# A change to a kernel

A Trainium2 kernel in Tile for eight cores. Each change is traced through the code before it is run; then its result is given, and at the end why.

## The inputs

From the reference program:

~~~python
kernel_name = 'mk_seq_postln_d1_jaxref_r4_feef26'
_drawn_inputs = setup_float32
def setup_float32(seed: int=0):
    np.random.seed(seed)
    _w = jnp.asarray
    def _L0_attn_setup():
        import jax, jax.numpy as jnp
        import numpy as np
        B, N, C = (8, 1024, 256)
        key = jax.random.key(0)
        k1, k2, k3 = jax.random.split(key, 3)
        x = jax.random.normal(k1, (B, N, C), dtype=jnp.float32)
        w_qkv = jax.random.normal(k2, (3 * C, C), dtype=jnp.float32) * C ** (-0.5)
        w_conv1 = jax.random.normal(k3, (C,), dtype=jnp.float32) * C ** (-0.5)
        return {'x': x, 'w_qkv': w_qkv, 'w_conv1': w_conv1}
    _L0_attn_in = _L0_attn_setup()
    def _L0_ffn_setup():
        import jax, jax.numpy as jnp
        import numpy as np
        D = 256
        H = 192
        E = 8
        K = 2
        NS = 2
        ROUTE_SCALE = 1.0
        def _gated_mlp(x, w1, w2):
            h = x @ w1.T
            y, g = jnp.split(h, 2, axis=-1)
            return y * jax.nn.silu(g) @ w2.T
        key = jax.random.key(0)
        ks = jax.random.split(key, 6)
        s = 0.02
        return {'x': jax.random.normal(ks[0], (2, 256, D), jnp.float32), 'gate_w': jax.random.normal(ks[1], (E, D), jnp.float32) * s, 'W1': jax.random.normal(ks[2], (E, 2 * H, D), jnp.float32) * s, 'W2': jax.random.normal(ks[3], (E, D, H), jnp.float32) * s, 'Ws1': jax.random.normal(ks[4], (2 * NS * H, D), jnp.float32) * s, 'Ws2': jax.random.normal(ks[5], (D, NS * H), jnp.float32) * s}
    _L0_ffn_in = _L0_ffn_setup()
    _d = {'L0_attn_x': _L0_attn_in['x'], 'L0_attn_w_qkv': _L0_attn_in['w_qkv'], 'L0_attn_w_conv1': _L0_attn_in['w_conv1'], 'L0_ffn_gate_w': _L0_ffn_in['gate_w'], 'L0_ffn_W1': _L0_ffn_in['W1'], 'L0_ffn_W2': _L0_ffn_in['W2'], 'L0_ffn_Ws1': _L0_ffn_in['Ws1'], 'L0_ffn_Ws2': _L0_ffn_in['Ws2']}
    _x0 = _d['L0_attn_x']
    _d['L0_attn_x'] = jax.random.normal(jax.random.fold_in(jax.random.key(0), 1), (2, 2048, 256), dtype=_x0.dtype)
    del _x0
    return _d
def setup_float32(seed=0):
    import zlib
    import numpy as np
    out = dict(_drawn_inputs(seed))
    spreads = {}
    factors = {'L0_ffn_gate_w': 8.0,
     'L0_ffn_W1': 8.0,
     'L0_ffn_W2': 8.0,
     'L0_ffn_Ws1': 2.875,
     'L0_ffn_Ws2': 2.794}
    for name, (base, spread) in spreads.items():
        noise = np.random.default_rng([zlib.crc32(name.encode()), seed]).standard_normal(out[name].shape)
        drawn = base * np.exp(spread * noise) if base else spread * noise
        out[name] = jnp.asarray(drawn.astype(out[name].dtype))
    for name, factor in factors.items():
        out[name] = (out[name] * factor).astype(out[name].dtype)
    return out
def setup_inputs():
    return {k: jnp.asarray(v).astype(jnp.bfloat16) for k, v in setup_float32(0).items()}
~~~

## The kernel

This version passes the check below.

~~~python
import ml_dtypes
import numpy as np
import concourse.tile as tile
from concourse import mybir
import concourse.bass as bass
import concourse.bass_isa as bass_isa
F32 = mybir.dt.float32
BF = mybir.dt.bfloat16
AF = mybir.ActivationFunctionType
ALU = mybir.AluOpType
AX = mybir.AxisListType
def input_shard_spec():
    return {
        "L0_attn_x": ("core_a", ("core_b", "hbm"), None),
        "L0_ffn_W1": (("core_a", "core_b"), None, "hbm"),
        "L0_ffn_W2": (("core_a", "core_b"), "hbm", None),
    }
def kernel(tc, ins, outs):
    nc = tc.nc
    x = ins["L0_attn_x"][:, :, :]
    wqkv = ins["L0_attn_w_qkv"][:, :]
    wc1 = ins["L0_attn_w_conv1"][:]
    gw = ins["L0_ffn_gate_w"]
    W1 = ins["L0_ffn_W1"]
    W2 = ins["L0_ffn_W2"]
    Ws1 = ins["L0_ffn_Ws1"][:, :]
    Ws2 = ins["L0_ffn_Ws2"][:, :]
    out = outs[0][:, :, :]
    NB = -1.0e30
    EPS = 1e-5
    tblnp = np.zeros((8, 16, 16), np.float32)
    selbnp = np.zeros((8, 16, 128), ml_dtypes.bfloat16)
    for c in range(8):
        for r in range(16):
            selbnp[c, r, :] = 1.0 if (r // 8) == (c // 4) else 0.0
            tblnp[c, r, 8 + r // 2] = 1.0
            for q in range(8):
                tblnp[c, r, q] = 0.0 if (q // 4) == (c // 4) else NB
    tbl_d = nc.inline_tensor(tblnp, name="own_sel_table")
    selb_d = nc.inline_tensor(selbnp, name="own_selb_table")
    selnp = np.zeros((8, 4, 128), ml_dtypes.bfloat16)
    for p in range(4):
        selnp[2 * p, p, :64] = 1.0
        selnp[2 * p + 1, p, 64:] = 1.0
    selp_d = nc.inline_tensor(selnp, name="own_selp_table")
    id_d = nc.inline_tensor(np.eye(128).astype(ml_dtypes.bfloat16), name="own_ident")
    from contextlib import ExitStack
    es = ExitStack()
    with es:
        cst = es.enter_context(tc.tile_pool(name="cst", bufs=1))
        wk = es.enter_context(tc.tile_pool(name="wk", bufs=4))
        pbig = es.enter_context(tc.tile_pool(name="pbig", bufs=4, space=bass.MemoryType.PSUM))
        pz = es.enter_context(tc.tile_pool(name="pz", bufs=1, space=bass.MemoryType.PSUM))
        psm = es.enter_context(tc.tile_pool(name="psm", bufs=2, space=bass.MemoryType.PSUM))
        x_sb = cst.tile([128, 4, 256], BF, name="x_sb")
        wq = cst.tile([128, 6, 256], BF, name="wq")
        wqv = wqkv.rearrange("(k p) d -> p k d", p=128)
        cw = cst.tile([128, 2], BF, name="cw")
        nc.scalar.dma_start(out=cw[:], in_=wc1.rearrange("(p k) -> p k", k=2))
        nc.sync.dma_start(out=x_sb[:], in_=x.flatten().rearrange("(p i d) -> p i d", p=128, i=4))
        nc.scalar.dma_start(out=wq[:, 0:2, :], in_=wqkv[0:256, :].rearrange("(p k) d -> p k d", k=2))
        ident = cst.tile([128, 128], BF, name="ident")
        nc.sync.dma_start(out=ident[:], in_=id_d[:, :])
        nc.sync.dma_start(out=wq[:, 2:6, :], in_=wqv[:, 2:6, :])
        w1n = cst.tile([128, 2, 384], BF, name="w1n")
        for e in range(2):
            nc.sync.dma_start(out=w1n[64 * e:64 * e + 64, :, :], in_=W1[e, :, :].rearrange("(s p j) d -> p s (j d)", s=2, p=64))
        w2n = cst.tile([128, 2, 192], BF, name="w2n")
        nc.sync.dma_start(out=w2n[:], in_=W2[:, :, :].rearrange("e p h -> p e h"))
        ws1n = cst.tile([128, 2, 768], BF, name="ws1n")
        nc.sync.dma_start(out=ws1n[:], in_=Ws1.rearrange("(s p j) d -> p s (j d)", s=2, p=128))
        gwn = cst.tile([8, 256], BF, name="gwn")
        nc.sync.dma_start(out=gwn[:], in_=gw[:, :])
        selp = cst.tile([8, 4, 128], BF, name="selp")
        nc.sync.dma_start(out=selp[:], in_=selp_d[:, :, :])
        ws2n = cst.tile([128, 2, 384], BF, name="ws2n")
        nc.sync.dma_start(out=ws2n[:], in_=Ws2.rearrange("(k p) h -> p k h", p=128))
        nc.scalar.preload_act_table_set("natural_log_exp_and_others")
        recv1 = cst.tile([16, 2, 256], BF, name="recv1")
        w1all = cst.tile([128, 8, 768], BF, name="w1all")
        w2all = cst.tile([128, 8, 384], BF, name="w2all")
        recvm = cst.tile([16, 8, 1], F32, name="recvm")
        recva = cst.tile([16, 2, 257], BF, name="recva")
        every = cst.tile([128, 8, 4, 256], BF, name="every")
        cc = es.enter_context(tc.collective(
            replica_groups=[list(range(8))],
            shared_outs=[recv1[:], recvm[:], recva[:], every[:], w1all[:], w2all[:]], sems=10))
        ET = mybir.EngineType
        es.enter_context(tc.manual_schedule(engines={ET.PE, ET.Activation, ET.DVE, ET.Pool}))
        ones = cst.tile([128, 512], BF, name="ones")
        nc.vector.memset(ones[:], 1.0)
        nhalf = cst.tile([128, 1], F32, name="nhalf")
        nc.vector.memset(nhalf[:], -0.5)
        dum = cst.tile([128, 1], F32, name="dum")
        nc.gpsimd.partition_all_reduce(dum[:], nhalf[:], 128, bass_isa.ReduceOp.max)
        pid = nc.gpsimd.partition_id()
        tbl = cst.tile([16, 16], F32, name="tbl")
        nc.gpsimd.dma_start(out=tbl[:], in_=tbl_d[:, :, :][bass.ds(pid, 1), :, :].rearrange("o r f -> (o r) f"))
        selb = cst.tile([16, 128], BF, name="selb")
        nc.gpsimd.dma_start(out=selb[:], in_=selb_d[:, :, :][bass.ds(pid, 1), :, :].rearrange("o r f -> (o r) f"))
        warm = pz.tile([128, 512], F32, name="z1")
        for i in range(5):
            nc.tensor.matmul(warm[:], lhsT=ones[:, 0:128], rhs=ones[:], start=True, stop=True)
        def evac(dst, src, eng):
            if eng == "v":
                nc.vector.tensor_copy(dst, src)
            else:
                nc.scalar.copy(dst, src)
        def transposes(dst, blocks, eng):
            n = len(blocks)
            pt = pbig.tile([128, n, 128], BF, name="big")
            for i, b in enumerate(blocks):
                nc.tensor.transpose(pt[:, i, :b.shape[0]], b, ident[:b.shape[0], :b.shape[0]])
            evac(dst, pt[:], eng)
        xT = cst.tile([128, 2, 512], BF, name="xT")
        xc = cst.tile([128, 4, 256], BF, name="xc")
        xcT = cst.tile([128, 2, 512], BF, name="xcT")
        wkT = cst.tile([128, 2, 2, 128], BF, name="wkT")
        wvT = cst.tile([128, 2, 2, 128], BF, name="wvT")
        gwT = cst.tile([128, 2, 8], BF, name="gwT")
        ws1T = cst.tile([128, 2, 768], BF, name="ws1T")
        ws2T = cst.tile([128, 2, 384], BF, name="ws2T")
        w1m = cst.tile([128, 768], BF, name="w1m")
        w2m = cst.tile([128, 384], BF, name="w2m")
        def w1b(p, k, j, s):
            c = (3 * s + j) * 128
            return ws1T[:, k, c:c + 128] if p == 4 else w1all[:, 2 * p + k, c:c + 128]
        def w2b(p, j):
            c = 128 * j
            return ws2T[:, :, c:c + 128] if p == 4 else w2all[:, 2 * p:2 * p + 2, c:c + 128]
        yq = cst.tile([128, 15, 512], BF, name="yq")
        order = [4, 0, 1, 2, 3]
        def u_xT(k, eng):
            transposes(xT[:, k, :].rearrange("p (b c) -> p b c", c=128), [x_sb[:, i, 128 * k:128 * k + 128] for i in range(4)], eng)
        def u_xcT(k, eng):
            transposes(xcT[:, k, :].rearrange("p (b c) -> p b c", c=128), [xc[:, i, 128 * k:128 * k + 128] for i in range(4)], eng)
        def u_wq(dst, off, eng):
            transposes(dst[:].rearrange("p a b c -> p (a b) c"),
                       [wq[:, off + kc, 128 * kd:128 * kd + 128] for kd in range(2) for kc in range(2)], eng)
        def u_ws1(kd, eng):
            transposes(ws1T[:, kd, :].rearrange("p (b q) -> p b q", q=128),
                       [ws1n[:, s, 256 * j + 128 * kd:256 * j + 128 * kd + 128] for s in range(2) for j in range(3)], eng)
        def u_ws2(eng):
            transposes(ws2T[:].rearrange("p k (j d) -> p (k j) d", j=3),
                       [ws2n[:, kd, :].rearrange("p (q j) -> p q j", j=3)[:, :, j] for kd in range(2) for j in range(3)], eng)
        def u_w1(s, eng):
            transposes(w1m[:, 384 * s:384 * s + 384].rearrange("p (b q) -> p b q", q=128),
                       [w1n[:, s, 128 * j:128 * j + 128] for j in range(3)], eng)
        def u_w2(eng):
            transposes(w2m[:].rearrange("p (j d) -> p j d", j=3),
                       [w2n[:].rearrange("p e (q j) -> p e q j", j=3)[:, :, :, j] for j in range(3)], eng)
        def u_y(n, eng):
            p, j = order[n // 3], n % 3
            yp = pbig.tile([128, 512], F32, name="big")
            for k in range(2):
                nc.tensor.matmul(yp[:], lhsT=w1b(p, k, j, 0), rhs=xcT[:, k, :], start=(k == 0), stop=(k == 1))
            evac(yq[:, n, :], yp[:], eng)
        sumg = cst.tile([128, 8], F32, name="sumg")
        nmean = cst.tile([128, 4], F32, name="nmean")
        mv1 = cst.tile([128, 4, 2], F32, name="mv1")
        xg = cst.tile([128, 4, 8], F32, name="xg")
        wvm = cst.tile([128, 2, 2], BF, name="wvm")
        def u_gw():
            gps = pbig.tile([128, 2, 8], BF, name="big")
            for k in range(2):
                nc.tensor.transpose(gps[:, k, :], gwn[:, 128 * k:128 * k + 128], ident[:8, :8])
            nc.vector.tensor_copy(gwT[:], gps[:])
        def u_xg():
            xg_ps = pbig.tile([128, 5, 8], F32, name="big")
            for i in range(4):
                for k in range(2):
                    nc.tensor.matmul(xg_ps[:, i, :], lhsT=xT[:, k, 128 * i:128 * i + 128], rhs=gwT[:, k, :], start=(k == 0), stop=(k == 1))
            for k in range(2):
                nc.tensor.matmul(xg_ps[:, 4, :], lhsT=ones[:, 0:128], rhs=gwT[:, k, :], start=(k == 0), stop=(k == 1))
            nc.vector.tensor_copy(sumg[:], xg_ps[:, 4, :])
            for i in range(4):
                nc.vector.scalar_tensor_tensor(out=xg[:, i, :], in0=sumg[:], scalar=nmean[:, i:i + 1], in1=xg_ps[:, i, :],
                                               op0=ALU.mult, op1=ALU.add)
        ws = cst.tile([128, 2], F32, name="wvs")
        def u_wv():
            pt = pbig.tile([128, 2, 2, 128], BF, name="big")
            for kd in range(2):
                for kc in range(2):
                    nc.tensor.transpose(pt[:, kd, kc, :], wq[:, 4 + kc, 128 * kd:128 * kd + 128], ident[:])
            for kd in range(2):
                nc.scalar.activation(wvT[:, kd, :, :], pt[:, kd, :, :], AF.Copy, accum_out=ws[:, kd:kd + 1])
        def u_wvm():
            nc.vector.tensor_scalar(wvm[:, :, 0:1], ws[:].unsqueeze(2), 1.0 / 256.0, None, op0=ALU.mult)
            nc.vector.scalar_tensor_tensor(out=wvm[:, :, 1:2], in0=ws[:].unsqueeze(2), scalar=1.0 / 256.0, in1=wvm[:, :, 0:1],
                                           op0=ALU.mult, op1=ALU.subtract)
        units = []
        def add(f, *a):
            units.append((f, a))
        for n in range(15):
            add(u_y, n, "a")
            if n == 1:
                add(u_ws2, "a")
        def fill(n):
            for _ in range(n):
                if units:
                    f, a = units.pop(0)
                    f(*a)
        ub = psm.tile([128, 256], F32, name="sm")
        for k in range(2):
            nc.tensor.matmul(ub[:], lhsT=cw[:, k:k + 1].to_broadcast([128, 128]), rhs=wq[:, k, :], start=(k == 0), stop=(k == 1))
        agent = cst.tile([128, 4], F32, name="agent")
        scr = cst.tile([128, 4, 256], F32, name="scr")
        scrx = cst.tile([128, 4, 256], BF, name="scrx")
        st1 = cst.tile([128, 4, 6], F32, name="st1")
        vxe = cst.tile([128, 4], F32, name="vxe")
        for i in range(4):
            nc.vector.tensor_tensor_reduce(out=scr[:, i, :], in0=x_sb[:, i, :], in1=ub[:], scale=1.0 / 16.0, scalar=0.0,
                                           op0=ALU.mult, op1=ALU.add, accum_out=agent[:, i:i + 1])
        xsum = cst.tile([128, 4], F32, name="xsum")
        for i in range(4):
            nc.scalar.activation(scrx[:, i, :], x_sb[:, i, :], AF.Copy, accum_out=xsum[:, i:i + 1])
        u_xT(0, "a")
        u_xT(1, "a")
        u_wq(wkT, 2, "a")
        agb = cst.tile([128, 4, 2], BF, name="agb")
        nc.vector.tensor_copy(agb[:, :, 0:1], agent[:].unsqueeze(2))
        nc.vector.tensor_tensor(out=agb[:, :, 1:2], in0=agent[:].unsqueeze(2), in1=agb[:, :, 0:1], op=ALU.subtract)
        scol_ps = psm.tile([128, 2], F32, name="sm")
        for k in range(2):
            for h in range(2):
                for i in range(4):
                    nc.tensor.matmul(scol_ps[:, k:k + 1], lhsT=x_sb[:, i, 128 * k:128 * k + 128], rhs=agb[:, i, h:h + 1],
                                     start=(i == 0 and h == 0), stop=(i == 3 and h == 1))
        u_w1(0, "a")
        nc.vector.tensor_scalar(nmean[:], xsum[:], -1.0 / 256.0, None, op0=ALU.mult)
        def f_xc(i):
            nc.vector.tensor_scalar(xc[:, i, :], x_sb[:, i, :], nmean[:, i:i + 1], None, op0=ALU.add)
        f_xc(0)
        f_xc(1)
        scol = cst.tile([128, 2, 2], BF, name="scol")
        nc.vector.tensor_copy(scol[:, :, 0:1], scol_ps[:].unsqueeze(2))
        nc.vector.tensor_tensor(out=scol[:, :, 1:2], in0=scol_ps[:].unsqueeze(2), in1=scol[:, :, 0:1], op=ALU.subtract)
        f_xc(2)
        klp = psm.tile([2, 256], F32, name="sm")
        for k in range(2):
            nc.tensor.matmul(klp[:], lhsT=scol[:, k, :], rhs=wkT[:, k, :, :].rearrange("p a b -> p (a b)"), start=(k == 0), stop=(k == 1))
        kl_sb = cst.tile([2, 2, 256], BF, name="kl_sb")
        nc.vector.tensor_copy(kl_sb[:, 0, :], klp[:])
        nc.vector.tensor_tensor(out=kl_sb[:, 1, :], in0=klp[:], in1=kl_sb[:, 0, :], op=ALU.subtract)
        inc1 = cc.remote_dma_broadcast_einops(recv1[:], kl_sb[:], remote_sem=cc.sems[0], repeat="R p h f -> S (R p) h f")
        cc.wait_inc(cc.sems[0], inc1, acquire=[recv1[:]])
        u_w1(1, "a")
        u_w2("a")
        for g in range(2):
            sl = slice(384 * g, 384 * g + 384)
            incw = cc.remote_dma_broadcast_einops(w1all[:, :, sl], w1m[:, sl], remote_sem=cc.sems[(7, 9)[g]], repeat="R p f -> S p R f")
            cc.wait_inc(cc.sems[(7, 9)[g]], incw, acquire=[w1all[:, :, sl]])
        incw2 = cc.remote_dma_broadcast_einops(w2all[:], w2m[:], remote_sem=cc.sems[8], repeat="R p f -> S p R f")
        cc.wait_inc(cc.sems[8], incw2, acquire=[w2all[:]])
        f_xc(3)
        u_ws1(0, "v")
        u_xcT(0, "v")
        u_xcT(1, "v")
        u_ws1(1, "v")
        u_wv()
        u_gw()
        fill(1)
        kl = psm.tile([128, 256], F32, name="sm")
        for h in range(2):
            nc.tensor.matmul(kl[:], lhsT=selb[:], rhs=recv1[:, h, :], start=(h == 0), stop=(h == 1))
        klc = pz.tile([128, 2], F32, name="z0")
        for k in range(2):
            for h in range(2):
                nc.tensor.matmul(klc[:, k:k + 1], lhsT=recv1[:, h, 128 * k:128 * k + 128], rhs=selb[:, 0:1], start=(h == 0), stop=(h == 1))
        nkm = cst.tile([128, 1], F32, name="nkm")
        nc.vector.tensor_reduce(out=nkm[:], in_=kl[:], axis=AX.X, op=ALU.max, negate=True)
        ecol = cst.tile([128, 2], F32, name="ecol")
        nc.scalar.activation(ecol[:], klc[:], AF.Exp, bias=nkm[:], scale=1.0)
        eb = cst.tile([128, 256], F32, name="eb")
        esum = cst.tile([128, 1], F32, name="esum")
        nc.scalar.activation(eb[:], kl[:], AF.Exp, bias=nkm[:], scale=1.0, accum_out=esum[:])
        ecb = cst.tile([128, 2, 2], BF, name="ecb")
        nc.vector.tensor_copy(ecb[:, :, 0:1], ecol[:].unsqueeze(2))
        nc.vector.tensor_tensor(out=ecb[:, :, 1:2], in0=ecol[:].unsqueeze(2), in1=ecb[:, :, 0:1], op=ALU.subtract)
        fill(1)
        u_wvm()
        kh = [(k, h) for k in range(2) for h in range(2)]
        b_ps = psm.tile([128, 2], F32, name="sm")
        for kd in range(2):
            for n, (k, h) in enumerate(kh):
                nc.tensor.matmul(b_ps[:, kd:kd + 1], lhsT=wq[:, 4 + k, 128 * kd:128 * kd + 128], rhs=ecb[:, k, h:h + 1], start=(n == 0), stop=(n == 3))
        bb = cst.tile([128, 2, 2], BF, name="bb")
        nc.vector.tensor_copy(bb[:, :, 0:1], b_ps[:].unsqueeze(2))
        nc.vector.tensor_tensor(out=bb[:, :, 1:2], in0=b_ps[:].unsqueeze(2), in1=bb[:, :, 0:1], op=ALU.subtract)
        rin = cst.tile([128, 1], F32, name="rin")
        nc.vector.reciprocal(rin[:], esum[:])
        for i in range(2):
            nc.vector.bn_stats(st1[:, i, :], x_sb[:, i, :])
        fill(1)
        l_ps = psm.tile([128, 4], F32, name="sm")
        for i in range(4):
            for n, (k, h) in enumerate(kh):
                nc.tensor.matmul(l_ps[:, i:i + 1], lhsT=xT[:, k, 128 * i:128 * i + 128], rhs=bb[:, k, h:h + 1], start=(n == 0), stop=(n == 3))
        lm = cst.tile([128, 1], F32, name="lm")
        nc.vector.tensor_reduce(out=lm[:], in_=l_ps[:], axis=AX.X, op=ALU.max)
        gm = cst.tile([128, 1], F32, name="gm")
        nc.gpsimd.partition_all_reduce(gm[:], lm[:], 128, bass_isa.ReduceOp.max)
        nlm = cst.tile([128, 1], F32, name="nlm")
        nc.vector.tensor_scalar(nlm[:], gm[:], rin[:], -1.0, op0=ALU.mult, op1=ALU.mult)
        pf = cst.tile([128, 4], F32, name="pf")
        nc.scalar.activation(pf[:], l_ps[:], AF.Exp, bias=nlm[:], scale=rin[:])
        pc = cst.tile([128, 4, 2], BF, name="pc")
        nc.vector.tensor_copy(pc[:, :, 0:1], pf[:].unsqueeze(2))
        nc.vector.tensor_tensor(out=pc[:, :, 1:2], in0=pf[:].unsqueeze(2), in1=pc[:, :, 0:1], op=ALU.subtract)
        incm = cc.remote_dma_broadcast_einops(recvm[:], nlm[0:16, :], remote_sem=cc.sems[1], repeat="R p f -> S p R f")
        cc.wait_inc(cc.sems[1], incm, acquire=[recvm[:]])
        u_xg()
        for i in range(2, 4):
            nc.vector.bn_stats(st1[:, i, :], x_sb[:, i, :])
        fill(3)
        yps = psm.tile([2, 257], F32, name="sm")
        for i in range(4):
            nc.tensor.matmul(yps[:, 0:256], lhsT=pc[:, i, :], rhs=x_sb[:, i, :], start=(i == 0), stop=(i == 3))
        for i in range(4):
            nc.tensor.matmul(yps[:, 256:257], lhsT=pc[:, i, :], rhs=ones[:, 0:1], start=(i == 0), stop=(i == 3))
        avs = cst.tile([2, 2, 257], BF, name="avs")
        nc.vector.tensor_copy(avs[:, 0, :], yps[:])
        nc.vector.tensor_tensor(out=avs[:, 1, :], in0=yps[:], in1=avs[:, 0, :], op=ALU.subtract)
        inca = cc.remote_dma_broadcast_einops(recva[:], avs[:], remote_sem=cc.sems[2], repeat="R p h f -> S (R p) h f")
        cc.wait_inc(cc.sems[2], inca, acquire=[recva[:]])
        fill(2)
        mm = cst.tile([16, 8], F32, name="mm")
        nc.vector.scalar_tensor_tensor(out=mm[:], in0=recvm[:].rearrange("p r o -> p (r o)"), scalar=-1.0, in1=tbl[:, 0:8], op0=ALU.mult, op1=ALU.add)
        nM = cst.tile([16, 1], F32, name="nM")
        nc.vector.tensor_reduce(out=nM[:], in_=mm[:], axis=AX.X, op=ALU.max, negate=True)
        wall = cst.tile([16, 8], F32, name="wall")
        nc.scalar.activation(wall[:], mm[:], AF.Exp, bias=nM[:], scale=1.0)
        wown = cst.tile([16, 1], F32, name="wown")
        scr8 = cst.tile([16, 8], F32, name="scr8")
        nc.vector.tensor_tensor_reduce(out=scr8[:], in0=wall[:], in1=tbl[:, 8:16], scale=1.0, scalar=0.0,
                                       op0=ALU.mult, op1=ALU.add, accum_out=wown[:])
        wob = cst.tile([16, 2], BF, name="wob")
        nc.vector.tensor_copy(wob[:, 0:1], wown[:])
        nc.vector.tensor_tensor(out=wob[:, 1:2], in0=wown[:], in1=wob[:, 0:1], op=ALU.subtract)
        for i in range(4):
            nc.vector.bn_aggr(mv1[:, i, :], st1[:, i, :])
        nc.vector.tensor_scalar(vxe[:].unsqueeze(2), mv1[:, :, 1:2], EPS, None, op0=ALU.add)
        fill(3)
        yc_ps = psm.tile([128, 3], F32, name="sm")
        wr = ((0, 0), (0, 1), (1, 0))
        for n, (a, h) in enumerate(wr):
            nc.tensor.matmul(yc_ps[:, 2:3], lhsT=wob[:, a:a + 1].to_broadcast([16, 128]), rhs=recva[:, h, 256:257], start=(n == 0), stop=(n == 2))
        for k in range(2):
            for n, (a, h) in enumerate(wr):
                nc.tensor.matmul(yc_ps[:, k:k + 1], lhsT=recva[:, h, 128 * k:128 * k + 128], rhs=wob[:, a:a + 1], start=(n == 0), stop=(n == 2))
        rtot = cst.tile([128, 1], F32, name="rtot")
        nc.vector.reciprocal(rtot[:], yc_ps[:, 2:3])
        yb = cst.tile([128, 2, 2], BF, name="yb")
        nc.vector.tensor_scalar(yb[:, :, 0:1], yc_ps[:, 0:2].unsqueeze(2), rtot[:], None, op0=ALU.mult)
        nc.vector.scalar_tensor_tensor(out=yb[:, :, 1:2], in0=yc_ps[:, 0:2].unsqueeze(2), scalar=rtot[:], in1=yb[:, :, 0:1],
                                       op0=ALU.mult, op1=ALU.subtract)
        fill(1)
        ac_ps = psm.tile([128, 4], F32, name="sm")
        av_ps = pz.tile([128, 256], F32, name="z1")
        km = [(k, h, m) for k in range(2) for h, m in ((0, 0), (0, 1), (1, 0))]
        for n, (k, h, m) in enumerate(km):
            nc.tensor.matmul(ac_ps[:, 2:3], lhsT=yb[:, k, h:h + 1].to_broadcast([128, 128]), rhs=wvm[:, k, m:m + 1], start=(n == 0), stop=(n == 5))
        for c in range(2):
            for n, (k, h) in enumerate(kh):
                nc.tensor.matmul(ac_ps[:, c:c + 1], lhsT=wvT[:, k, c, :], rhs=yb[:, k, h:h + 1], start=(n == 0), stop=(n == 3))
        for n, (k, h) in enumerate(kh):
            nc.tensor.matmul(av_ps[:], lhsT=yb[:, k, h:h + 1].to_broadcast([128, 128]),
                             rhs=wvT[:, k, :, :].rearrange("p a b -> p (a b)"), start=(n == 0), stop=(n == 3))
        amean = cst.tile([128, 1], F32, name="amean")
        nc.vector.tensor_copy(amean[:], ac_ps[:, 2:3])
        avcol = cst.tile([128, 2], F32, name="avcol")
        nc.vector.tensor_scalar(avcol[:], ac_ps[:, 0:2], amean[:], None, op0=ALU.subtract)
        avcb = cst.tile([128, 2, 2], BF, name="avcb")
        nc.vector.tensor_copy(avcb[:, :, 0:1], avcol[:].unsqueeze(2))
        nc.vector.tensor_tensor(out=avcb[:, :, 1:2], in0=avcol[:].unsqueeze(2), in1=avcb[:, :, 0:1], op=ALU.subtract)
        sta = cst.tile([128, 6], F32, name="sta")
        nc.vector.bn_stats(sta[:], av_ps[:])
        mva = cst.tile([128, 2], F32, name="mva")
        nc.vector.bn_aggr(mva[:], sta[:])
        avhl = cst.tile([128, 2, 256], BF, name="avhl")
        nc.scalar.copy(avhl[:, 0, :], av_ps[:])
        q_ps = psm.tile([128, 12], F32, name="sm")
        for i in range(4):
            for n, (k, h) in enumerate(kh):
                nc.tensor.matmul(q_ps[:, i:i + 1], lhsT=xT[:, k, 128 * i:128 * i + 128], rhs=avcb[:, k, h:h + 1], start=(n == 0), stop=(n == 3))
        for n, (k, h) in enumerate(kh):
            nc.tensor.matmul(q_ps[:, 4:12], lhsT=avcb[:, k, h:h + 1].to_broadcast([128, 128]), rhs=gwT[:, k, :], start=(n == 0), stop=(n == 3))
        var = cst.tile([128, 4], F32, name="var")
        nc.vector.scalar_tensor_tensor(out=var[:], in0=q_ps[:, 0:4], scalar=2.0 / 256.0, in1=vxe[:], op0=ALU.mult, op1=ALU.add)
        lnv = cst.tile([128, 4], F32, name="lnv")
        nc.scalar.activation(lnv[:], var[:], AF.Ln, bias=mva[:, 1:2], scale=1.0)
        R = cst.tile([128, 4], F32, name="R")
        nc.scalar.activation(R[:], lnv[:], AF.Exp, scale=-0.5)
        xga = cst.tile([128, 4, 8], F32, name="xga")
        m8 = cst.tile([128, 4, 8], F32, name="m8")
        df = cst.tile([128, 4, 8], F32, name="df")
        dfr = cst.tile([128, 4, 8], F32, name="dfr")
        msk = cst.tile([128, 4, 8], F32, name="msk")
        nc.vector.tensor_tensor(out=xga[:], in0=xg[:], in1=q_ps[:, 4:12].unsqueeze(1).to_broadcast([128, 4, 8]), op=ALU.add)
        for i in range(4):
            nc.vector.max(out=m8[:, i, :], in_=xga[:, i, :])
        nc.vector.tensor_tensor(out=df[:], in0=xga[:], in1=m8[:, :, 0:1].to_broadcast([128, 4, 8]), op=ALU.subtract)
        nc.vector.tensor_tensor(out=msk[:], in0=xga[:], in1=m8[:, :, 1:2].to_broadcast([128, 4, 8]), op=ALU.is_ge)
        cy_ps = psm.tile([128, 15], F32, name="sm")
        def f_cy(n0, n1):
            for n in range(n0, n1):
                p, j = order[n // 3], n % 3
                for m, (k, h) in enumerate(kh):
                    nc.tensor.matmul(cy_ps[:, n:n + 1], lhsT=w1b(p, k, j, 0), rhs=avcb[:, k, h:h + 1], start=(m == 0), stop=(m == 3))
        fill(2)
        f_cy(0, 9)
        dg = cst.tile([128, 4, 128], BF, name="dg")
        for i in range(4):
            if i % 2:
                nc.scalar.activation(dg[:, i, :], ident[:], AF.Copy, scale=R[:, i:i + 1])
            else:
                nc.vector.tensor_scalar(dg[:, i, :], ident[:], R[:, i:i + 1], None, op0=ALU.mult)
        rb_ps = psm.tile([128, 512], F32, name="sm")
        nc.tensor.matmul(rb_ps[:], lhsT=ones[:, 0:128], rhs=dg[:].rearrange("p i t -> p (i t)"), start=True, stop=True)
        nc.vector.tensor_tensor(out=dfr[:], in0=df[:], in1=R[:].unsqueeze(2).to_broadcast([128, 4, 8]), op=ALU.mult)
        ex = cst.tile([128, 4, 8], F32, name="ex")
        nc.scalar.activation(ex[:], dfr[:], AF.Exp)
        nc.vector.tensor_tensor(out=avhl[:, 1, :], in0=av_ps[:], in1=avhl[:, 0, :], op=ALU.subtract)
        cy = cst.tile([128, 15], F32, name="cy")
        fill(100)
        f_cy(9, 15)
        Wball = cst.tile([128, 5, 512], BF, name="Wball")
        x1T = cst.tile([128, 2, 512], BF, name="x1T")
        ADDY = (11, 12, 13, 14)
        def x1half(h):
            rb = Wball[:, 0, :] if h else rb_ps
            for k in range(2):
                nc.vector.scalar_tensor_tensor(out=x1T[:, k, 256 * h:256 * h + 256], in0=xcT[:, k, 256 * h:256 * h + 256],
                                               scalar=avcol[:, k:k + 1], in1=rb[:, 256 * h:256 * h + 256], op0=ALU.add, op1=ALU.mult)
        x1half(0)
        nc.scalar.copy(Wball[:, 0, :], rb_ps[:])
        def yadd(*ns):
            for n in ns:
                nc.scalar.activation(yq[:, n, :], yq[:, n, :], AF.Identity, bias=cy[:, n:n + 1], scale=1.0)
        zp = [pz.tile([128, 2, 256], F32, name=f"z{h}") for h in range(2)]
        sw_t = {}
        a_t = {}
        gp_t = {}
        def f_g(h, ns):
            gp = pbig.tile([128, 2, 256], F32, name="big")
            for m, n in enumerate(ns):
                p, j = order[n // 3], n % 3
                for k in range(2):
                    nc.tensor.matmul(gp[:, m, :], lhsT=w1b(p, k, j, 1), rhs=x1T[:, k, 256 * h:256 * h + 256], start=(k == 0), stop=(k == 1))
            s = wk.tile([128, 2, 256], BF, name="s")
            L = len(ns)
            nc.scalar.activation(s[:, :L, :], gp[:, :L, :], AF.Silu)
            gp_t[h, ns] = s
        def f_a(h, ns, eng):
            s = gp_t[h, ns]
            L = len(ns)
            sw = wk.tile([128, 2, 256], BF, name="sw")
            w0, w1 = ns[0] // 3, ns[-1] // 3
            wb = Wball[:, w0:w1 + 1, 256 * h:256 * h + 256]
            if w0 == w1 and L == 2:
                wb = wb.to_broadcast([128, 2, 256])
            e = nc.gpsimd if eng == "p" else nc.vector
            e.tensor_tensor(out=sw[:, :L, :], in0=s[:, :L, :], in1=wb, op=ALU.mult)
            a = wk.tile([128, 2, 256], BF, name="a")
            if all(n in ADDY for n in ns):
                nc.vector.tensor_tensor(out=a[:, :L, :], in0=yq[:, ns[0]:ns[0] + L, 256 * h:256 * h + 256], in1=sw[:, :L, :], op=ALU.mult)
                a_t[h, ns] = a
                return
            for m, n in enumerate(ns):
                nc.vector.scalar_tensor_tensor(out=a[:, m, :], in0=yq[:, n, 256 * h:256 * h + 256], scalar=cy[:, n:n + 1], in1=sw[:, m, :],
                                               op0=ALU.add, op1=ALU.mult)
            a_t[h, ns] = a
        def f_z(h, ns):
            a = a_t[h, ns]
            for m, n in enumerate(ns):
                p, j = order[n // 3], n % 3
                for i in range(2):
                    nc.tensor.matmul(zp[h][:, i, :].rearrange("p (k d) -> p k d", k=2), lhsT=a[:, m, 128 * i:128 * i + 128],
                                     rhs=w2b(p, j),
                                     start=False, stop=(n == 14), skip_group_check=True)
        def f_res(h):
            for i in range(2):
                for m, r in enumerate((x_sb[:, 2 * h + i, :], avhl[:, 0, :], avhl[:, 1, :])):
                    nc.tensor.matmul(zp[h][:, i, :], lhsT=dg[:, 2 * h + i, :], rhs=r, start=(i == 0 and m == 0), stop=False, skip_group_check=True)
        sme = cst.tile([128, 4], F32, name="sme")
        rse = cst.tile([128, 4], F32, name="rse")
        wm = cst.tile([128, 4, 8], F32, name="wm")
        wd = cst.tile([128, 4, 8], BF, name="wd")
        wt = cst.tile([8, 512], BF, name="wt")
        def gate1():
            nc.vector.tensor_reduce(out=sme[:], in_=ex[:], axis=AX.X, op=ALU.add)
            nc.vector.reciprocal(rse[:], sme[:])
            nc.vector.tensor_tensor(out=rse[:], in0=rse[:], in1=R[:], op=ALU.mult)
            nc.vector.tensor_tensor(out=wm[:], in0=ex[:], in1=msk[:], op=ALU.mult)
            nc.vector.tensor_tensor(out=wd[:], in0=wm[:], in1=rse[:].unsqueeze(2).to_broadcast([128, 4, 8]), op=ALU.mult)
        def gate2():
            wt_ps = psm.tile([8, 512], BF, name="sm")
            for i in range(4):
                nc.tensor.transpose(wt_ps[:, 128 * i:128 * i + 128], wd[:, i, :], ident[:])
            nc.vector.tensor_copy(wt[:], wt_ps[:])
        def gate3(p, eng):
            wb_ps = psm.tile([128, 512], F32, name="sm")
            nc.tensor.matmul(wb_ps[:], lhsT=selp[:, p, :], rhs=wt[:], start=True, stop=True)
            evac(Wball[:, 1 + p, :], wb_ps[:], eng)
        t_st = cst.tile([128, 4, 6], F32, name="st2")
        mv2 = cst.tile([128, 4, 2], F32, name="mv2")
        ve2 = cst.tile([128, 4], F32, name="ve2")
        r2 = cst.tile([128, 4], F32, name="r2")
        nmr = cst.tile([128, 4], F32, name="nmr")
        mine = cst.tile([128, 4, 256], BF, name="mine")
        outv = out.rearrange("b n d -> (b n d)").rearrange("(r p i d) -> p r i d", r=8, p=128, i=4)
        def ln_stats(h):
            for i in (2 * h, 2 * h + 1):
                nc.vector.bn_stats(t_st[:, i, :], zp[h][:, i % 2, :])
            for i in (2 * h, 2 * h + 1):
                nc.vector.bn_aggr(mv2[:, i, :], t_st[:, i, :])
            nc.vector.tensor_scalar(ve2[:, 2 * h:2 * h + 2].unsqueeze(2), mv2[:, 2 * h:2 * h + 2, 1:2], EPS, None, op0=ALU.add)
        def ln_pow(h):
            sl = slice(2 * h, 2 * h + 2)
            nc.gpsimd.tensor_tensor(out=r2[:, sl], in0=ve2[:, sl], in1=nhalf[:].to_broadcast([128, 2]), op=ALU.pow)
        def ln_out(h):
            sl = slice(2 * h, 2 * h + 2)
            if h:
                nc.vector.tensor_scalar(mine[:, 2, :], zp[1][:, 0, :], mv2[:, 2, 0:1], r2[:, 2:3], op0=ALU.subtract, op1=ALU.mult)
            nc.vector.scalar_tensor_tensor(out=nmr[:, sl].unsqueeze(2), in0=mv2[:, sl, 0:1], scalar=-1.0, in1=r2[:, sl].unsqueeze(2), op0=ALU.mult, op1=ALU.mult)
            for i in (2 * h, 2 * h + 1):
                if i != 2:
                    nc.scalar.activation(mine[:, i, :], zp[h][:, i % 2, :], AF.Identity, bias=nmr[:, i:i + 1], scale=r2[:, i:i + 1])
        def ln_send(h):
            for i in (2 * h, 2 * h + 1):
                inc = cc.remote_dma_broadcast_einops(every[:, :, i, :], mine[:, i, :], remote_sem=cc.sems[3 + i], repeat="R p f -> S p R f")
                cc.wait_inc(cc.sems[3 + i], inc, acquire=[every[:, :, i, :]])
                nc.sync.dma_start(out=outv[:, :, i, :], in_=every[:, :, i, :])
        G = [(0, (0, 1)), (0, (2,)), (1, (0, 1)), (1, (2,))]
        for h in range(2):
            for n in range(3, 15, 2):
                G.append((h, (n, n + 1)))
        f_g(*G[0])
        gate1()
        f_res(0)
        f_g(*G[1])
        nc.vector.tensor_copy(cy[:], cy_ps[:])
        x1half(1)
        gate2()
        f_a(*G[0], "p")
        f_g(*G[2])
        gate3(0, "a")
        f_g(*G[3])
        f_a(*G[1], "p")
        gate3(1, "a")
        f_res(1)
        f_z(*G[0])
        f_g(*G[4])
        gate3(2, "a")
        f_a(*G[2], "v")
        f_z(*G[1])
        f_g(*G[5])
        gate3(3, "a")
        f_a(*G[3], "v")
        f_z(*G[2])
        for t in range(3, len(G)):
            if t == 10:
                ln_stats(0)
            if t == 12:
                ln_out(0)
            if 6 <= t + 3 < len(G):
                f_g(*G[t + 3])
            if t in (3, 4, 5, 6):
                yadd(8 + t)
            if t + 1 < len(G):
                f_a(*G[t + 1], "v" if t in (5, 8, 11, 13, 14) else "p")
            if t == 11:
                ln_pow(0)
            if t == 13:
                ln_send(0)
            f_z(*G[t])
        ln_stats(1)
        ln_pow(1)
        ln_out(1)
        ln_send(1)
~~~

## The check

Each version is built for the chip and then run in the instruction-level simulator with its race detector on. The run must end, and the outputs must be finite and agree with the reference within bounds. A version can fail by a data race, a semaphore race, a deadlock, NaN or inf, wrong values, a read of memory that it has not written, or a refusal by the build. The simulator fills memory that was never written with NaN and refuses most reads of bytes that still belong to an earlier tile. Tile gives a tile its slot at its first write; tiles of one tag take their slots in the order in which the code first writes them, while other ready work may be reordered; a deadlock over slots is found when the kernel is built. The race detector takes semaphore waits and drains, with what follows from them, as order. Queue order serves between TensorE's matmuls and transposes, except in the row-tile case below; on another engine it does not order a compute instruction's write after an earlier compute instruction's read, whatever the distance. It also counts as data races, when nothing orders them, two engines on one PSUM bank and 32-partition quadrant, reads included; two matmuls from different row tiles of one tiling mode into one bank and quadrant; and two Pool instructions in which different Q7 cores both read or both write the same 16 partitions, the cores being counted from each operand's start partition. A wait on an engine's compute instruction covers its earlier compute instructions. Most reads of SBUF or PSUM bytes last written under another tensor's name are refused, padding included.

## Change 1, to the kernel above

~~~diff
--- before.py
+++ after.py
@@ -4,6 +4,7 @@
 from concourse import mybir
 import concourse.bass as bass
 import concourse.bass_isa as bass_isa
+from concourse.replica_groups import get_cc_xor_peer_info
 F32 = mybir.dt.float32
 BF = mybir.dt.bfloat16
 AF = mybir.ActivationFunctionType
@@ -527,9 +528,21 @@
                 if i != 2:
                     nc.scalar.activation(mine[:, i, :], zp[h][:, i % 2, :], AF.Identity, bias=nmr[:, i:i + 1], scale=r2[:, i:i + 1])
         def ln_send(h):
+            sl = slice(2 * h, 2 * h + 2)
+            sem = cc.sems[3 + h]
+            for arm in tc.SwitchCoreId([ET.Pool], n=128):
+                me = arm.logical % 8
+                base = arm.logical - me
+                to = get_cc_xor_peer_info(arm.logical, me, node_id_4=arm.node_id_4)
+                cc.remote_dma(every[:, me, sl, :], mine[:, sl, :], remote_sem=sem, pid=to.peer_pid,
+                              routing_id=to.peer_routing_id, dma_engine_mask=to.peer_dma_mask)
+                if me == 0:
+                    n = 0
+                    for r in range(8):
+                        frm = get_cc_xor_peer_info(base + r, r, node_id_4=arm.node_id_4)
+                        n += bin(frm.peer_dma_mask).count("1")
+                    cc.wait_inc(sem, n, acquire=[every[:, :, sl, :]])
             for i in (2 * h, 2 * h + 1):
-                inc = cc.remote_dma_broadcast_einops(every[:, :, i, :], mine[:, i, :], remote_sem=cc.sems[3 + i], repeat="R p f -> S p R f")
-                cc.wait_inc(cc.sems[3 + i], inc, acquire=[every[:, :, i, :]])
                 nc.sync.dma_start(out=outv[:, :, i, :], in_=every[:, :, i, :])
         G = [(0, (0, 1)), (0, (2,)), (1, (0, 1)), (1, (2,))]
         for h in range(2):
~~~

### Trace

1. Hunks in order.
   - Hunk 1 imports `get_cc_xor_peer_info`. No buffer is touched.
   - Hunk 2 is in `ln_send(h)`. Two `remote_dma_broadcast_einops` calls per half (one per `i`, on `cc.sems[3 + i]`, each followed by a wait) go away. A `tc.SwitchCoreId([ET.Pool], n=128)` block comes in, with one `cc.remote_dma` per arm, from `mine[:, sl, :]` to `every[:, me, sl, :]`, on `cc.sems[3 + h]`.
   - A `cc.wait_inc` with `acquire=[every[:, :, sl, :]]` is built only in arms where `me == 0`.
   - The two `nc.sync.dma_start(out=outv[:, :, i, :], in_=every[:, :, i, :])` per half stay, outside the switch. No PSUM bank, pool tag or tile size changes.

2. Semaphore numbering. Before, `cc.sems[3 + i]` for i = 0..3 used 3, 4, 5, 6. Now h = 0 uses 3 and h = 1 uses 4. The others in use are 0 (`inc1`), 1 (`incm`), 2 (`inca`), 7 and 9 (`incw`), and 8 (`incw2`). Does 3 or 4 meet another stream? No line gives either to a different transfer, and the two halves have separate numbers. Numbers 5 and 6 become idle out of `sems=10`, which takes nothing from any wait.

3. Shapes and indices. For h = 0, `sl` is 0:2, the source `mine[:, 0:2, :]` is [128, 2, 256] BF, and the destination `every[:, me, 0:2, :]` is [128, 2, 256] BF. For h = 1, `sl` is 2:4 with the same shapes. `every` is [128, 8, 4, 256] and `me` runs 0..7, so nothing goes out of bounds. Dim 0 carries the 128 partitions on both sides and the dtype is equal, so no cast is asked for. The operands are SBUF on both sides, which DMA may reach.

4. Are the sent values ready? In `ln_out(0)` both `mine[:, 0, :]` and `mine[:, 1, :]` come from `nc.scalar.activation`. In `ln_out(1)`, `mine[:, 2, :]` comes from `nc.vector.tensor_scalar` and `mine[:, 3, :]` from the activation. The calls stand at t = 12 and t = 13 for half 0, and at the tail for half 1, so all four are written in code before the sends. Tile tracks these reads through the tile access history. This question ends with no fault.

5. Who receives? The arms by hand, taking the helper by its name as an exclusive-or on the core number:
   - logical 0: me = 0, base = 0, peer 0 ^ 0 = 0. It sends to itself, slot 0.
   - logical 3: me = 3, base = 0, peer 3 ^ 3 = 0. It sends to core 0, slot 3.
   - logical 7: me = 7, peer 7 ^ 7 = 0, slot 7.
   - logical 8 to 15 repeat this with base = 8 for another group.
   
   So the broadcast has become a gather into the group's first core. The helper's body is not printed, but the next step does not need it.

6. Count the writes against the reads without that reading of the name. Each core runs one arm per half, and the arm has exactly one `cc.remote_dma` naming one `pid`, not a loop over peers. Eight cores therefore make 8 slot writes per half over the whole group. The stores are outside the switch, so all 8 cores read `every[:, :, i, :]`, which is 8 slots each, or 64 slot reads per half-set. The removed `repeat="R p f -> S p R f"` broadcasts filled all 64. Whatever peer the helper returns, at least 56 of the 64 are without a writer. With the gather, they are exactly the 8 slots on each of cores 1 to 7.

7. Does anything else write `every` under that name on cores 1 to 7? The lines naming it are `every = cst.tile([128, 8, 4, 256], BF, name="every")`, its place in `shared_outs`, the new send and acquire, and the store. There is no memset and no local copy of `mine` into `every`. Being in `shared_outs` opens the tile to peers and moves no data. The `acquire` moves none either, and it stands only under `if me == 0:`. So on core 5, for instance, the store of i = 0 reads 128 × 8 × 256 BF elements that no instruction and no peer has ever written.

8. Could the wait on core 0 be wrong as well? There n sums `bin(frm.peer_dma_mask).count("1")` over senders base + 0 .. base + 7, each with the mask of its own transfer to base. The sender of slot r uses the same call, `get_cc_xor_peer_info(arm.logical, me, ...)`, as `dma_engine_mask`, so waited and sent counts are formed from the same masks. How many increments `remote_dma` posts per engine is not printed. If one per engine in the mask, the wait passes only after all eight transfers have landed, since each increment lands after its engine's data, as the Trainium skill's DMA page describes. The unseen helper leaves this side open, but it does not alter step 7.

9. Does a missing wait make cores 1 to 7 hang or race? They have no wait on semaphores 3 and 4, so nothing stops them. No remote write arrives in their `every`, so no unordered pair forms there. Their stores on the sync queue simply go ahead. In core 0, the acquire names `every[:, :, sl, :]`, covering both `i` of that half, so its stores have an order to follow.

10. Can the reads on the seven cores be harmless? The check says unwritten memory is filled with NaN, and a read of memory that a version has not written is a failure by itself. The store is unconditional, with no core test around it. The store on each of the seven cores takes in the unwritten bytes, since `outv` spans all `r=8` parts. How the outputs of several cores are gathered for comparison is not printed. A check of core 0's output alone would find good data there, but the unwritten read itself still takes place on the others.

11. Weighing. The certain fault, on every schedule, is the store from `every` on cores 1 to 7: the gather fills one core while all eight read. The first met is half 0's `every[:, :, 0, :]`, issued after the send at t = 13. The fault would be reported as a read of never-written memory. The nearest other report is NaN in the output, the same bytes seen later. Semaphore counts and shapes give no earlier fault. The forecast is a failure by reading memory never written. The remaining doubt is whether only core 0 is looked at.

Verdict before the run: it reads memory that it has not written, or goes out of bounds (chance of passing: 10 in 100).

### Result

The version read memory that it had not written, or went out of bounds.

~~~text
concourse.bass_interp.WorkerFailure: Worker process crashed during simulation: 2 (exit code 1), 3 (exit code 1), 4 (exit code 1), 5 (exit code 1), 6 (exit code 1), 7 (exit code 1), 8 (exit code 1)
Worker 2 raised RuntimeError: Attempt to read data for sbuf tensor every_137 (id: 21) accessed memory that's uninitialized
(The other workers' errors are in this exception's `raised`, and on stderr.)
~~~

## Why change 1 failed

Another version passed the same check. Against the failing version:

~~~diff
--- before.py
+++ after.py
@@ -76,6 +76,7 @@
         nc.sync.dma_start(out=selp[:], in_=selp_d[:, :, :])
         ws2n = cst.tile([128, 2, 384], BF, name="ws2n")
         nc.sync.dma_start(out=ws2n[:], in_=Ws2.rearrange("(k p) h -> p k h", p=128))
+        spid = nc.sync.partition_id()
         nc.scalar.preload_act_table_set("natural_log_exp_and_others")
         recv1 = cst.tile([16, 2, 256], BF, name="recv1")
         w1all = cst.tile([128, 8, 768], BF, name="w1all")
@@ -542,8 +543,9 @@
                         frm = get_cc_xor_peer_info(base + r, r, node_id_4=arm.node_id_4)
                         n += bin(frm.peer_dma_mask).count("1")
                     cc.wait_inc(sem, n, acquire=[every[:, :, sl, :]])
-            for i in (2 * h, 2 * h + 1):
-                nc.sync.dma_start(out=outv[:, :, i, :], in_=every[:, :, i, :])
+            with tc.If(spid == 0):
+                for i in (2 * h, 2 * h + 1):
+                    nc.sync.dma_start(out=outv[:, :, i, :], in_=every[:, :, i, :])
         G = [(0, (0, 1)), (0, (2,)), (1, (0, 1)), (1, (2,))]
         for h in range(2):
             for n in range(3, 15, 2):
~~~

The new `ln_send` sends each core's `mine[:, sl, :]` once, to one `pid`. If the helper is the exclusive-or its name suggests, the destination is the group's first core: me ^ me = 0. The removed `repeat="R p f -> S p R f"` broadcasts had filled all eight slots of `every` on every core, which protected the same stores in the passing kernel.

`nc.sync.dma_start(out=outv[:, :, i, :], in_=every[:, :, i, :])` still runs on all cores. Per half that is 64 slot reads against 8 writes, so 56 have no writer. Seven workers, 2 to 8, crashed and worker 2's message names `every_137`. Worker 1 is likely core 0.

The join explains why they did not stall. A dependent after the join waits for the largest count over the arms, and the join pads the other arms up to it. A padded count brings no data.

`spid = nc.sync.partition_id()` and `with tc.If(spid == 0):` leave the store to the one filled core. This removes the read itself. Cores 1 to 7 then store nothing, which the check accepts.

The rule against reading unwritten memory comes from the check and the message. On a chip (not run), those cores would store leftover SBUF bytes to `out`; whether anyone uses their `out` is not printed.

The trace in hindsight. The deciding step was 6, which counted 8 writes against 64 reads, and 7 found no other writer.

Step 9 is false in "They have no wait on semaphores 3 and 4", and so in "nothing stops them" and "simply go ahead": the stores come after the join, so they wait for the largest count over the arms, and padding meets it. The conclusion that nothing hangs still stands.

Step 5 guessed the unseen helper's rule. Seven crashed workers and the pass with a `spid == 0` store support it. That pass also settles step 8's open count in the simulator, and step 10's doubt: stores by one core satisfy the check.

To carry over. When a broadcast becomes a send to one core, count the slots written per receiving core against every later read of the buffer, and check that reads outside the switch run only where data arrives.
